# A change to a kernel

A Trainium2 kernel in Tile for eight cores. Each change is traced through the code before it is run; then its result is given, and at the end why.

## The inputs

From the reference program:

~~~python
kernel_name = 'mk_xattn_seq_d1_seqx_r4_68bafb'
~~~

The reference program's inputs, by name, type and shape, before any split over the cores:

~~~text
x: bfloat16 [8, 256, 256]
ctx_1024: bfloat16 [8, 77, 256]
L0_xattn_sa_wq: bfloat16 [256, 256]
L0_xattn_sa_bq: bfloat16 [256]
L0_xattn_sa_wk: bfloat16 [256, 256]
L0_xattn_sa_bk: bfloat16 [256]
L0_xattn_sa_wv: bfloat16 [256, 256]
L0_xattn_sa_bv: bfloat16 [256]
L0_xattn_sa_wo: bfloat16 [256, 256]
L0_xattn_sa_bo: bfloat16 [256]
L0_xattn_ca_wq: bfloat16 [256, 256]
L0_xattn_ca_bq: bfloat16 [256]
L0_xattn_ca_wk: bfloat16 [256, 256]
L0_xattn_ca_bk: bfloat16 [256]
L0_xattn_ca_wv: bfloat16 [256, 256]
L0_xattn_ca_bv: bfloat16 [256]
L0_xattn_ca_wo: bfloat16 [256, 256]
L0_xattn_ca_bo: bfloat16 [256]
L0_xattn_ln1_g: bfloat16 [256]
L0_xattn_ln1_b: bfloat16 [256]
L0_xattn_ln2_g: bfloat16 [256]
L0_xattn_ln2_b: bfloat16 [256]
L0_xattn_ln3_g: bfloat16 [256]
L0_xattn_ln3_b: bfloat16 [256]
L0_xattn_router_w: bfloat16 [256, 8]
L0_xattn_router_b: bfloat16 [8]
L0_xattn_e_w1: bfloat16 [8, 256, 1024]
L0_xattn_e_b1: bfloat16 [8, 1024]
L0_xattn_e_w2: bfloat16 [8, 1024, 256]
L0_xattn_e_b2: bfloat16 [8, 256]
~~~

## The kernel

This version passes the check below.

~~~python
import contextlib
import concourse.bass as bass
from concourse import mybir
F32 = mybir.dt.float32
BF16 = mybir.dt.bfloat16
U32 = mybir.dt.uint32
AF = mybir.ActivationFunctionType
ALU = mybir.AluOpType
P = 128
D = 256
H = 16
HD = 16
S = 256
SE = 77
E = 8
FF = 1024
PRE = "L0_xattn_"
LAG = 4
NF = 6
NY = 2
DIRECT = [0, 2, 2, 1, 1, 1, 1, 1]
WARM = 0.107
PE_SCALE = 0.62
def input_shard_spec():
    c = ("core_a", "core_b", "hbm")
    return {"x": (c, None, None), "ctx_1024": (c, None, None)}
def kernel(tc, ins, outs):
    nc = tc.nc
    W = {k[len(PRE):]: v for k, v in ins.items() if k.startswith(PRE)}
    out = outs[0]
    nc.scalar.preload_act_table_set("natural_log_exp_and_others")
    with contextlib.ExitStack() as es:
        cp = es.enter_context(tc.tile_pool(name="const", bufs=1))
        wp = es.enter_context(tc.tile_pool(name="work", bufs=2))
        ps = es.enter_context(tc.tile_pool(name="ps", bufs=2, space=bass.MemoryType.PSUM))
        def bank(tag, dt=F32):
            return ps.tile([P, 2048 // (4 if dt == F32 else 2)], dt, name=tag, tag=tag, bufs={"st": 4, "b": 3}[tag])
        wz = cp.tile([P, P], BF16, name="wz")
        with tc.high_priority():
            nc.vector.memset(wz[:], 0.0)
        wb = ps.tile([P, 512], F32, name="wb", tag="wb", bufs=1)
        def keep_warm():
            nc.tensor.matmul(wb[:, 0:P], lhsT=wz[:], rhs=wz[:], start=True, stop=True)
        wst, rows, bc = {}, {}, {}
        def load_w(n, eng):
            t = cp.tile([P, 2, D], BF16, name="w_" + n)
            eng.dma_start(out=t[:], in_=W[n][:, :].rearrange("(c p) n -> p c n", p=P))
            wst[n] = t
        def load_row(n, eng, width=D):
            t = cp.tile([1, width], BF16, name="row_" + n)
            eng.dma_start(out=t[:], in_=W[n][:].rearrange("(o d) -> o d", o=1))
            rows[n] = t
        def load_bc(n, eng):
            t = cp.tile([P, D], BF16, name="bc_" + n)
            eng.dma_start(out=t[:], in_=W[n][:].partition_broadcast(P))
            bc[n] = t
        ident = cp.tile([P, P], BF16, name="ident")
        mneg = cp.tile([P, 4, P], BF16, name="mneg")
        with tc.high_priority():
            nc.vector.memset(ident[:], 1.0)
            nc.gpsimd.affine_select(out=ident[:], in_=ident[:], pattern=[[1, P]], compare_op=ALU.is_equal,
                                    fill=0.0, base=0, channel_multiplier=-1)
            nc.vector.memset(mneg[:], 0.0)
            sel = nc.gpsimd.affine_select(out=mneg[:], in_=mneg[:], pattern=[[0, 4], [1, P]], compare_op=ALU.is_ge,
                                          fill=-1e30, base=0, channel_multiplier=-1)
        x_sb = [cp.tile([P, D], BF16, name=f"x{t}") for t in range(2)]
        ctx_sb = cp.tile([SE, D], BF16, name="ctx_sb")
        nc.sync.dma_start(out=x_sb[0][:], in_=ins["x"][0, 0:P, :])
        load_w("sa_wk", nc.sync)
        load_row("sa_bk", nc.scalar)
        load_row("sa_bq", nc.scalar)
        load_w("sa_wq", nc.sync)
        load_w("sa_wv", nc.sync)
        load_bc("sa_bv", nc.scalar)
        nc.sync.dma_start(out=x_sb[1][:], in_=ins["x"][0, P:S, :])
        load_w("sa_wo", nc.sync)
        load_bc("sa_bo", nc.scalar)
        load_bc("ln1_g", nc.scalar)
        load_bc("ln1_b", nc.scalar)
        load_w("ca_wk", nc.sync)
        load_w("ca_wv", nc.sync)
        load_w("ca_wq", nc.sync)
        load_w("ca_wo", nc.sync)
        with tc.issue_after(sel.ins):
            nc.gpsimd.dma_start(out=ctx_sb[:], in_=ins["ctx_1024"][0])
            load_row("ca_bk", nc.gpsimd)
            load_bc("ca_bv", nc.gpsimd)
            load_row("ca_bq", nc.gpsimd)
            load_bc("ca_bo", nc.gpsimd)
            load_bc("ln2_g", nc.gpsimd)
            load_bc("ln2_b", nc.gpsimd)
            b1r = cp.tile([64, P], BF16, name="b1r")
            nc.gpsimd.dma_start(out=b1r[:], in_=W["e_b1"][:, :].flatten().rearrange("(r p) -> r p", p=P))
        par = cp.tile([P, 2], F32, name="par")
        ones = cp.tile([1, P], BF16, name="ones")
        nc.vector.memset(ones[:], 1.0)
        eps = cp.tile([P, 1], F32, name="eps")
        nc.vector.memset(eps[:], 1e-5)
        onesf = cp.tile([P, P], F32, name="onesf")
        nc.vector.memset(onesf[:], 1.0)
        shift = cp.tile([P, 1], F32, name="shift")
        nc.vector.memset(shift[:], -25.0)
        nhalf = cp.tile([P, 1], F32, name="nhalf")
        nc.vector.memset(nhalf[:], -0.5)
        for q in range(2):
            nc.vector.reduce_sum(out=par[:, q:q + 1], in_=ident[:].rearrange("p (a b j) -> p b a j", b=2, j=HD)[:, q],
                                 axis=mybir.AxisListType.XY)
        parb = cp.tile([P, 2, 2 * P], F32, name="parb")
        for q in range(2):
            nc.vector.tensor_copy(out=parb[:, q, :], in_=par[:, q:q + 1].broadcast_to([P, 2 * P]))
        iota8 = cp.tile([P, E], F32, name="iota8")
        nc.gpsimd.iota(iota8[:], pattern=[[1, E]], base=0, channel_multiplier=0, allow_small_or_imprecise_dtypes=True)
        rw = cp.tile([P, 2, E], BF16, name="rw")
        nc.gpsimd.dma_start(out=rw[:], in_=W["router_w"][:, :].rearrange("(c p) n -> p c n", p=P))
        load_row("router_b", nc.gpsimd, E)
        eb2 = cp.tile([E, D], BF16, name="eb2")
        nc.gpsimd.dma_start(out=eb2[:], in_=W["e_b2"][:, :])
        load_bc("ln3_g", nc.gpsimd)
        load_bc("ln3_b", nc.gpsimd)
        w1, w2 = [], []
        for e in range(E):
            w1.append(cp.tile([P, 2, FF], BF16, name=f"w1_{e}"))
            w2.append(cp.tile([P, 8, D], BF16, name=f"w2_{e}"))
            nc.sync.dma_start(out=w1[e][:], in_=W["e_w1"][e].rearrange("(c p) n -> p c n", p=P))
            nc.sync.dma_start(out=w2[e][:], in_=W["e_w2"][e].rearrange("(c p) n -> p c n", p=P))
        def copy(eng, o, i):
            if eng is nc.scalar:
                nc.scalar.copy(out=o, in_=i)
            else:
                eng.tensor_copy(out=o, in_=i)
        def transpose_to(name, src, n, tag):
            dst = cp.tile([P, 2, n], BF16, name=name)
            pt = bank(tag, BF16)
            for c in range(2):
                nc.tensor.transpose(pt[:, c * P:c * P + n], src[:, c * P:(c + 1) * P], ident[0:n, 0:n])
            nc.vector.tensor_copy(out=dst[:], in_=pt[:, 0:2 * P].rearrange("p (c q) -> p c q", q=P)[:, :, 0:n])
            return dst
        def proj_T(w, b, n, tag):
            pq = bank(tag)
            for c in range(2):
                nc.tensor.matmul(pq[:, c * P:c * P + n], lhsT=b[:, c * P:(c + 1) * P], rhs=ones[:, 0:n], start=(c == 0), stop=False)
            def go(actT):
                for c in range(2):
                    for k in range(2):
                        nc.tensor.matmul(pq[:, c * P:c * P + n], lhsT=w[:, k, c * P:(c + 1) * P], rhs=actT[:, k, :],
                                         start=False, stop=(c == 1 and k == 1))
                return pq[:, 0:2 * P].rearrange("p (c q) -> p c q", q=P)
            return go
        def evac_q(name, pq):
            r = cp.tile([P, 2, 2, P], BF16, name=name)
            nc.vector.tensor_tensor(out=r[:].rearrange("p a c q -> p a (c q)"), in1=parb[:],
                                    in0=pq.rearrange("p c q -> p (c q)").unsqueeze(1).broadcast_to([P, 2, 2 * P]), op=ALU.mult)
            return r
        last = [None]
        def normalize(name, o3, sums):
            Osb = cp.tile([P, D], BF16, name=name)
            rs = wp.tile([P, H], F32, name="rs")
            nc.vector.reciprocal(out=rs[:], in_=o3[:, :, HD])
            nc.vector.tensor_tensor(out=Osb[:].rearrange("p (h j) -> p h j", j=HD), in0=o3[:, :, 0:HD],
                                    in1=rs[:].unsqueeze(2).broadcast_to([P, H, HD]), op=ALU.mult)
            if sums is not None:
                nc.vector.tensor_copy(out=sums, in_=o3[:, :, HD])
            return Osb
        def attention_max(name, Q, parts, tag):
            op = bank(tag)
            o3 = op[:, 0:H * (HD + 1)].rearrange("p (h j) -> p h j", j=HD + 1)
            tot = sum(nk for _, _, nk, _ in parts)
            for h in range(H):
                c, i, par_ = h // 8, (h % 8) // 2, h % 2
                st = bank("st")
                off = 0
                for KT, V, nk, masked in parts:
                    if masked:
                        nc.tensor.matmul(st[:, off:off + nk], lhsT=mneg[:, 0, :], rhs=ident[:, 0:nk], start=(off == 0), stop=False)
                    nc.tensor.matmul(st[:, off:off + nk], lhsT=Q[32 * i:32 * i + 32, par_, c, :], rhs=KT[32 * i:32 * i + 32, c, :],
                                     start=(off == 0 and not masked), stop=(off + nk == tot))
                    off += nk
                nm = wp.tile([P, 1], F32, name="nm")
                nc.vector.reduce_max(out=nm[:], in_=st[:, 0:tot], axis=mybir.AxisListType.X)
                nc.vector.tensor_scalar_mul(out=nm[:], in0=nm[:], scalar1=-0.25)
                pe = wp.tile([P, S], BF16, name="pe")
                last[0] = nc.scalar.activation(out=pe[:, 0:tot], in_=st[:, 0:tot], func=AF.Exp, bias=nm[:], scale=0.25)
                off = 0
                pts = []
                for KT, V, nk, masked in parts:
                    pt = bank("st", BF16)
                    nc.tensor.transpose(pt[0:nk, 0:P], pe[:, off:off + nk], ident[:])
                    pT = wp.tile([P, P], BF16, name="pTm", bufs=4)
                    nc.vector.tensor_copy(out=pT[0:nk, :], in_=pt[0:nk, 0:P])
                    pts.append(pT)
                    off += nk
                for j, (KT, V, nk, masked) in enumerate(parts):
                    nc.tensor.matmul(o3[:, h, :], lhsT=pts[j][0:nk, :], rhs=V[0:nk, h, :], start=(j == 0), stop=(j == len(parts) - 1))
            return normalize(name, o3, None)
        def layernorm(src, g, b, dst, on_pool=False):
            st = wp.tile([P, 6], F32, name="st")
            nc.vector.bn_stats(out=st[:], in_=src)
            mv = wp.tile([P, 2], F32, name="mv")
            nc.vector.bn_aggr(out=mv[:], in_=st[:])
            rstd = wp.tile([P, 1], F32, name="rstd")
            if on_pool:
                ve = wp.tile([P, 1], F32, name="ve")
                nc.vector.tensor_scalar_add(out=ve[:], in0=mv[:, 1:2], scalar1=1e-5)
                nc.gpsimd.tensor_tensor(out=rstd[:], in0=ve[:], in1=nhalf[:], op=ALU.pow)
            else:
                lv = wp.tile([P, 1], F32, name="lv")
                nc.scalar.activation(out=lv[:], in_=mv[:, 1:2], func=AF.Ln, bias=eps[:], scale=1.0)
                nc.scalar.activation(out=rstd[:], in_=lv[:], func=AF.Exp, scale=-0.5)
            t_ = wp.tile([P, D], F32, name="lnt")
            nc.vector.scalar_tensor_tensor(out=t_[:], in0=src, scalar=mv[:, 0:1], in1=g[:], op0=ALU.subtract, op1=ALU.mult)
            nc.vector.scalar_tensor_tensor(out=dst, in0=t_[:], scalar=rstd[:], in1=b[:], op0=ALU.mult, op1=ALU.add)
        def out_proj_ln(name, Osb, wo, bo, resid, g, b, tag, on_pool=False):
            OT = transpose_to(name + "_OT", Osb, P, tag)
            po = bank(tag)
            nc.tensor.matmul(po[:, 0:D], lhsT=ident[:], rhs=resid[:], start=True, stop=False)
            nc.tensor.matmul(po[:, 0:D], lhsT=ident[:], rhs=bo[:], start=False, stop=False)
            for c in range(2):
                nc.tensor.matmul(po[:, 0:D], lhsT=OT[:, c, :], rhs=wo[:, c, :], start=False, stop=(c == 1))
            dst = cp.tile([P, D], BF16, name=name)
            layernorm(po[:, 0:D], g, b, dst[:], on_pool)
            return dst
        sums = cp.tile([P, 4, H], F32, name="sums")
        def self_out(t, Osb, n=""):
            return out_proj_ln(f"x1_{t}{n}", Osb, wst["sa_wo"], bc["sa_bo"], x_sb[t], bc["ln1_g"], bc["ln1_b"], "b")
        def cross_q(t, x1, n=""):
            x1T = transpose_to(f"x1T{t}{n}", x1, P, "b")
            return evac_q(f"Qc{t}{n}", proj_T(wst["ca_wq"], rows["ca_bq"], P, "b")(x1T))
        def cross_out(t, x1, Ocb, n=""):
            return out_proj_ln(f"x2_{t}{n}", Ocb, wst["ca_wo"], bc["ca_bo"], x1, bc["ln2_g"], bc["ln2_b"], "b", on_pool=(t == 1))
        gd = cp.tile([P, 1], F32, name="gd")
        def load_gelu():
            g = nc.scalar.activation(out=gd[:], in_=eps[:], func=AF.Gelu)
            after_exps(g)
            last[0] = g
        def after_exps(a):
            tc.add_manual_dep(a.ins, last[0].ins.name,
                              mybir.DependencyInfo(mybir.DependencyClass.NoSync, mybir.DependencyReason.DATA),
                              reason="one activation table switch")
        PE, DVE, ACT, POOL = nc.tensor, nc.vector, nc.scalar, nc.gpsimd
        ROUTER = [DVE] * 3 + [ACT] + [DVE] * 7 + [ACT] + [DVE] * 6
        def router_steps(t, x2T, n=''):
            pl = bank("b")
            nc.tensor.matmul(pl[:, 0:E], lhsT=ones[:], rhs=rows["router_b"][:], start=True, stop=False)
            for c in range(2):
                nc.tensor.matmul(pl[:, 0:E], lhsT=x2T[:, c, :], rhs=rw[:, c, :], start=False, stop=(c == 1))
            yield
            f = {k: wp.tile([P, w], F32, name=k) for k, w in
                 dict(lg=8, m8=8, nm1=1, t8=8, d8=8, e8=8, s8=1, r8=1, fi=2, df=1, te=1, wa=2, c0=E).items()}
            i8 = wp.tile([P, 8], U32, name="i8")
            C = cp.tile([P, E], F32, name=f"C{t}{n}")
            Cb = wp.tile([P, E], BF16, name="Cb")
            nc.vector.tensor_copy(out=f["lg"][:], in_=pl[:, 0:E])
            yield
            nc.vector.max_with_indices(f["m8"][:], i8[:], f["lg"][:])
            yield
            nc.vector.tensor_scalar_mul(out=f["nm1"][:], in0=f["m8"][:, 0:1], scalar1=-0.5)
            yield
            after_exps(nc.scalar.activation(out=f["t8"][:], in_=f["m8"][:], func=AF.Tanh, bias=f["nm1"][:], scale=0.5))
            yield
            nc.vector.tensor_scalar(out=f["d8"][:], in0=f["t8"][:], scalar1=-1.0, scalar2=1.0, op0=ALU.mult, op1=ALU.add)
            yield
            nc.vector.reciprocal(out=f["d8"][:], in_=f["d8"][:])
            yield
            nc.vector.scalar_tensor_tensor(out=f["e8"][:], in0=f["t8"][:], scalar=1.0, in1=f["d8"][:], op0=ALU.add, op1=ALU.mult)
            yield
            nc.vector.reduce_sum(out=f["s8"][:], in_=f["e8"][:], axis=mybir.AxisListType.X)
            yield
            nc.vector.reciprocal(out=f["r8"][:], in_=f["s8"][:])
            yield
            nc.vector.tensor_copy(out=f["fi"][:], in_=i8[:, 0:2])
            yield
            nc.vector.tensor_scalar(out=f["df"][:], in0=f["e8"][:, 0:1], scalar1=f["e8"][:, 1:2], scalar2=f["r8"][:], op0=ALU.subtract, op1=ALU.mult)
            yield
            after_exps(nc.scalar.activation(out=f["te"][:], in_=f["df"][:], func=AF.Tanh, scale=0.5))
            yield
            nc.vector.tensor_scalar(out=f["wa"][:, 0:1], in0=f["te"][:], scalar1=0.5, scalar2=0.5, op0=ALU.mult, op1=ALU.add)
            yield
            nc.vector.tensor_scalar(out=f["wa"][:, 1:2], in0=f["te"][:], scalar1=-0.5, scalar2=0.5, op0=ALU.mult, op1=ALU.add)
            yield
            nc.vector.tensor_scalar(out=f["c0"][:], in0=iota8[:], scalar1=f["fi"][:, 0:1], scalar2=f["wa"][:, 0:1], op0=ALU.is_equal, op1=ALU.mult)
            yield
            nc.vector.tensor_scalar(out=C[:], in0=iota8[:], scalar1=f["fi"][:, 1:2], scalar2=f["wa"][:, 1:2], op0=ALU.is_equal, op1=ALU.mult)
            yield
            nc.vector.tensor_add(out=C[:], in0=C[:], in1=f["c0"][:])
            yield
            nc.vector.tensor_copy(out=Cb[:], in_=C[:])
            yield C, Cb
        def router(t, x2T, n=""):
            return list(router_steps(t, x2T, n))[-1]
        def acc_steps(t, x2, Cb, n=''):
            pt = bank("b", BF16)
            nc.tensor.transpose(pt[0:E, 0:P], Cb[:], ident[:])
            yield
            CT = cp.tile([E, P], BF16, name=f"CT{t}{n}")
            nc.vector.tensor_copy(out=CT[:], in_=pt[0:E, 0:P])
            yield
            pa = bank("b")
            nc.tensor.matmul(pa[:, 0:D], lhsT=ident[:], rhs=x2[:], start=True, stop=False)
            nc.tensor.matmul(pa[:, 0:D], lhsT=CT[:], rhs=eb2[:], start=False, stop=True)
            yield
            acc = cp.tile([P, D], F32, name=f"acc{t}{n}")
            nc.vector.tensor_copy(out=acc[:], in_=pa[:, 0:D])
            yield acc
        def acc_init(t, x2, Cb, n=''):
            return list(acc_steps(t, x2, Cb, n))[-1]
        def ffn1_steps(e, x2T, direct):
            hT = wp.tile([P, 8, P], BF16, name="hT", bufs=LAG + 3)
            pre = wp.tile([P, 8, P], BF16, name="pre", bufs=LAG + 3) if direct < 2 else None
            def mm(g):
                ph = bank("st")
                for k in range(4):
                    f = 4 * g + k
                    for c in range(2):
                        nc.tensor.matmul(ph[:, k * P:(k + 1) * P], lhsT=w1[e][:, c, f * P:(f + 1) * P],
                                         rhs=x2T[:, c, :], start=(c == 0), stop=(c == 1))
                return ph
            def evac(g, ph):
                if g >= 2 - direct:
                    for k in range(4):
                        f = 4 * g + k
                        after_exps(nc.scalar.activation(out=hT[:, f, :], in_=ph[:, k * P:(k + 1) * P], func=AF.Gelu,
                                                        bias=b1c[:, e * 8 + f:e * 8 + f + 1]))
                else:
                    nc.vector.tensor_tensor(out=pre[:, 4 * g:4 * g + 4, :], in0=ph[:].rearrange("p (k q) -> p k q", q=P),
                                            in1=b1c[:, e * 8 + 4 * g:e * 8 + 4 * g + 4].unsqueeze(2).broadcast_to([P, 4, P]), op=ALU.add)
            def gelu():
                m = 8 - 4 * direct
                if m:
                    after_exps(nc.scalar.activation(out=hT[:, 0:m, :], in_=pre[:, 0:m, :], func=AF.Gelu))
                return hT
            return mm, evac, gelu
        def ffn1(e, x2T, direct):
            mm, evac, gelu = ffn1_steps(e, x2T, direct)
            for g in range(2):
                evac(g, mm(g))
            return gelu()
        def ffn2_steps(e, acc, C, hT):
            py = bank("b")
            for f in range(8):
                nc.tensor.matmul(py[:, 0:D], lhsT=hT[:, f, :], rhs=w2[e][:, f, :], start=(f == 0), stop=(f == 7))
            yield
            if acc is None:
                acc, C = yield
            nc.vector.scalar_tensor_tensor(out=acc[:], in0=py[:, 0:D], scalar=C[:, e:e + 1], in1=acc[:],
                                           op0=ALU.mult, op1=ALU.add)
            yield
        def ffn2(e, acc, C, hT):
            for _ in ffn2_steps(e, acc, C, hT):
                pass
        dve_last = [None]
        tasks = {}
        val = {}
        def task(name, eng, dur, deps, fn, rank, acq=None, n=1, rel=None, at=0.0):
            tasks[name] = dict(eng=eng, dur=dur, deps=deps, fn=fn, rank=rank, acq=acq, n=n, rel=rel, at=at)
        def run_tasks():
            bufs = {"st": 4, "b": 3}
            freed = {k: [] for k in bufs}
            slots = {k: 0 for k in bufs}
            owned, end, free = {}, {}, {}
            todo = list(tasks)
            while todo:
                best = None
                for nm in todo:
                    k = tasks[nm]
                    if any(d not in end for d in k["deps"]):
                        continue
                    st = max([k["at"], free.get(k["eng"], 0.0)]
                             + [end[d] + (0.1 if tasks[d]["eng"] is k["eng"] else 0.2) for d in k["deps"]])
                    if k["acq"]:
                        need = slots[k["acq"]] + k["n"] - bufs[k["acq"]]
                        if any(freed[k["acq"]][i] is None for i in range(max(need, 0))):
                            continue
                        if need > 0:
                            st = max(st, max(freed[k["acq"]][:need]) + 0.15)
                    key = (st + 0.15 * k["rank"], k["rank"], nm)
                    if best is None or key < best[0]:
                        best = (key, nm, st)
                _, nm, st = best
                k = tasks[nm]
                todo.remove(nm)
                if k["acq"]:
                    owned[nm] = (k["acq"], slots[k["acq"]], k["n"])
                    slots[k["acq"]] += k["n"]
                    freed[k["acq"]] += [None] * k["n"]
                if k["eng"] is PE:
                    for _ in range(int((st - free.get(PE, 0.5) - 0.04) / WARM)):
                        keep_warm()
                val[nm] = k["fn"]()
                end[nm] = free[k["eng"]] = st + k["dur"] * (PE_SCALE if k["eng"] is PE else 1.0)
                if k["rel"]:
                    owner, j0, n = k["rel"] if isinstance(k["rel"], tuple) else (k["rel"], 0, None)
                    tag, i, own = owned[owner]
                    for j in range(j0, j0 + (n or own)):
                        freed[tag][i + j] = end[nm]
        def t_transpose(key, name, src, n, tag, rank, deps, at=0.0):
            def pe():
                pt = bank(tag, BF16)
                for c in range(2):
                    nc.tensor.transpose(pt[:, c * P:c * P + n], src()[:, c * P:(c + 1) * P], ident[0:n, 0:n])
                return pt
            def dve():
                dst = cp.tile([P, 2, n], BF16, name=name)
                dve_last[0] = nc.vector.tensor_copy(out=dst[:], in_=val[key + "_pe"][:, 0:2 * P].rearrange("p (c q) -> p c q", q=P)[:, :, 0:n])
                return dst
            task(key + "_pe", PE, 0.21, deps, pe, rank, acq=tag, at=at)
            task(key, DVE, 0.2, [key + "_pe"], dve, rank, rel=key + "_pe")
        def t_proj(key, wn, bn, n, tag, rank, xT, evac, dur, at=0.0, bias_at=0.0, bias_after=None):
            if bias_after is None:
                task(key + "_pe", PE, 0.64, [xT], lambda: proj_T(wst[wn], rows[bn], n, tag)(val[xT]), rank, acq=tag, at=at)
                task(key, DVE, dur, [key + "_pe"], lambda: evac(val[key + "_pe"]), rank, rel=key + "_pe")
                return
            task(key + "_b", PE, 0.22, bias_after, lambda: proj_T(wst[wn], rows[bn], n, tag), rank, acq=tag, at=bias_at)
            task(key + "_pe", PE, 0.43, [xT, key + "_b"], lambda: val[key + "_b"](val[xT]), rank, at=at)
            task(key, DVE, dur, [key + "_pe"], lambda: evac(val[key + "_pe"]), rank, rel=key + "_b")
        def t_kT(name, n):
            def go(pq):
                kt = cp.tile([P, 2, n], BF16, name=name)
                nc.vector.tensor_copy(out=kt[:], in_=pq[:, :, 0:n])
                return kt
            return go
        def t_v(key, name, wn, bn, n, tag, rank, xT, at=0.0, after=[]):
            def pe():
                pv = bank(tag)
                nc.tensor.matmul(pv[0:n, 0:D], lhsT=ident[:, 0:n], rhs=bc[bn][:], start=True, stop=False)
                for c in range(2):
                    nc.tensor.matmul(pv[0:n, 0:D], lhsT=val[xT][:, c, :], rhs=wst[wn][:, c, :], start=False, stop=(c == 1))
                return pv
            def dve():
                v = vt[name]
                nc.vector.tensor_copy(out=v[0:n, :, 0:HD], in_=val[key + "_pe"][0:n, 0:D].rearrange("p (h j) -> p h j", j=HD))
                return v
            task(key + "_pe", PE, 0.64, [xT] + after, pe, rank, acq=tag, at=at)
            task(key, DVE, 0.33, [key + "_pe"], dve, rank, rel=key + "_pe")
        vt = {}
        for name in ("V0", "V1", "Vc"):
            vt[name] = cp.tile([P, H, HD + 1], BF16, name=name)
            nc.vector.memset(vt[name][:, :, HD:HD + 1], 1.0)
        def t_scores(key, qk, kk, nk, rank, masked=None, causal=False, bias=None):
            def pe():
                st = val[masked + "a"] + val[masked + "b"] if masked else [bank("st") for i in range(4)]
                Q_, KT_ = val[qk], val[kk]
                for c in range(2):
                    for i in range(4):
                        nc.tensor.matmul(st[i][0:nk, c * 2 * P:(c + 1) * 2 * P], lhsT=KT_[32 * i:32 * i + 32, c, :],
                                         rhs=Q_[32 * i:32 * i + 32, :, c, :],
                                         start=not masked, stop=(c == 1 or not masked))
                return st
            def exp(i):
                pT = wp.tile([P, 4, P], BF16, name="pT", bufs=20)
                kw = {"bias": bias[0:nk, :]} if bias is not None else {}
                last[0] = nc.scalar.activation(out=pT[0:nk].rearrange("p t q -> p (t q)"), in_=val[key + "_s"][i][0:nk, :],
                                               func=AF.Exp, scale=0.25, **kw)
                return pT
            def mask(i):
                pT = val[f"{key}_e{i}"]
                nc.gpsimd.affine_select(out=pT[:], in_=pT[:], pattern=[[0, 4], [1, P]], compare_op=ALU.is_ge,
                                        fill=0.0, base=0, channel_multiplier=-1)
                return pT
            sk = key + "_s"
            if masked:
                task(sk, PE, 0.45, [qk, kk, masked + "b"], pe, rank)
            else:
                task(sk, PE, 0.45, [qk, kk], pe, rank, acq="st", n=4)
            for i in range(4):
                task(f"{key}_e{i}", ACT, 0.57 if bias is not None else 0.48, [sk] + ([f"{key}_e{i - 1}"] if i else []), lambda i=i: exp(i), rank,
                     rel=(masked + "ab"[i // 2], i % 2, 1) if masked else (sk, i, 1))
                if causal:
                    task(f"{key}_m{i}", POOL, 0.58, [f"{key}_e{i}"], lambda i=i: mask(i), rank)
            return [f"{key}_{'m' if causal else 'e'}{i}" for i in range(4)]
        def t_attn(key, name, parts, sl, tag, rank):
            def pe():
                op = bank(tag)
                o3 = op[:, 0:H * (HD + 1)].rearrange("p (h j) -> p h j", j=HD + 1)
                for i in range(4):
                    for cq in range(4):
                        h = 8 * (cq // 2) + 2 * i + cq % 2
                        for j, (e, v, nk) in enumerate(parts):
                            nc.tensor.matmul(o3[:, h, :], lhsT=val[e[i]][0:nk, cq, :], rhs=val[v][0:nk, h, :],
                                             start=(j == 0), stop=(j == len(parts) - 1))
                return o3
            task(key + "_pv", PE, 0.35 * len(parts), [d for e, v, nk in parts for d in e + [v]], pe, rank, acq=tag)
            task(key, DVE, 0.75, [key + "_pv"], lambda: normalize(name, val[key + "_pv"], sums[:, sl, :]), rank, rel=key + "_pv")
        def t_out(key, name, o, wn, bn, resid, rdep, g, b, tag, rank, on_pool):
            t_transpose(key + "_OT", name + "_OT", lambda: val[o], P, tag, rank, [o])
            def pe0():
                po = bank(tag)
                nc.tensor.matmul(po[:, 0:D], lhsT=ident[:], rhs=resid()[:], start=True, stop=False)
                nc.tensor.matmul(po[:, 0:D], lhsT=ident[:], rhs=bc[bn][:], start=False, stop=False)
                return po
            def pe1():
                for c in range(2):
                    nc.tensor.matmul(val[key + "_po"][:, 0:D], lhsT=val[key + "_OT"][:, c, :], rhs=wst[wn][:, c, :], start=False, stop=(c == 1))
            def stats():
                st = wp.tile([P, 6], F32, name="st")
                nc.vector.bn_stats(out=st[:], in_=val[key + "_po"][:, 0:D])
                mv = wp.tile([P, 2], F32, name="mv")
                nc.vector.bn_aggr(out=mv[:], in_=st[:])
                if on_pool:
                    ve = wp.tile([P, 1], F32, name="ve")
                    nc.vector.tensor_scalar_add(out=ve[:], in0=mv[:, 1:2], scalar1=1e-5)
                    return mv, ve
                return mv, None
            def rstd():
                mv, ve = val[key + "_st"]
                r = wp.tile([P, 1], F32, name="rstd")
                if on_pool:
                    nc.gpsimd.tensor_tensor(out=r[:], in0=ve[:], in1=nhalf[:], op=ALU.pow)
                else:
                    lv = wp.tile([P, 1], F32, name="lv")
                    nc.scalar.activation(out=lv[:], in_=mv[:, 1:2], func=AF.Ln, bias=eps[:], scale=1.0)
                    nc.scalar.activation(out=r[:], in_=lv[:], func=AF.Exp, scale=-0.5)
                return r
            def center():
                t_ = wp.tile([P, D], F32, name="lnt")
                nc.vector.scalar_tensor_tensor(out=t_[:], in0=val[key + "_po"][:, 0:D], scalar=val[key + "_st"][0][:, 0:1], in1=bc[g][:],
                                               op0=ALU.subtract, op1=ALU.mult)
                return t_
            def scale():
                dst = cp.tile([P, D], BF16, name=name)
                nc.vector.scalar_tensor_tensor(out=dst[:], in0=val[key + "_c"][:], scalar=val[key + "_r"][:], in1=bc[b][:], op0=ALU.mult, op1=ALU.add)
                return dst
            task(key + "_po", PE, 0.43, [key + "_OT_pe"] + rdep, pe0, rank, acq=tag)
            task(key + "_wo", PE, 0.43, [key + "_OT", key + "_po"], pe1, rank)
            task(key + "_st", DVE, 0.6, [key + "_wo"], stats, rank)
            task(key + "_r", POOL if on_pool else ACT, 0.5, [key + "_st"], rstd, rank)
            task(key + "_c", DVE, 0.4, [key + "_st"], center, rank, rel=key + "_po")
            task(key, DVE, 0.4, [key + "_c", key + "_r"], scale, rank)
        def t_masks(g):
            st = [bank("st") for i in range(2)]
            for i in range(2):
                nc.tensor.matmul(st[i][:], lhsT=ident[:], rhs=mneg[:].rearrange("p t q -> p (t q)"), start=True, stop=False)
            return st
        task("m0a", PE, 0.85, [], lambda: t_masks(0), 0, acq="st", n=2, at=2.3)
        task("m0b", PE, 0.85, ["m0a", "Q0_pe"], lambda: t_masks(1), 0, acq="st", n=2)
        for t in range(2):
            tag = "b"
            xk = f"xT{t}"
            t_transpose(xk, xk, lambda t=t: x_sb[t], P, tag, t, [], at=[2.4, 5.0][t])
            t_proj(f"K{t}", "sa_wk", "sa_bk", P, tag, t, xk, t_kT(f"KT{t}", P), 0.33, at=3.7, bias_at=2.6, bias_after=[xk + "_pe"] if t == 0 else None)
            t_proj(f"Q{t}", "sa_wq", "sa_bq", P, tag, t, xk, lambda pq, t=t: evac_q(f"Q{t}", pq), 0.6, at=4.4, bias_at=2.6, bias_after=[f"K{t}_b"] if t == 0 else None)
            t_v(f"V{t}", f"V{t}", "sa_wv", "sa_bv", P, tag, t, xk, at=4.8, after=["s00_s"] if t == 0 else [])
        t_transpose("cT", "cT", lambda: ctx_sb, SE, "b", 2, ["V1"], at=6.5)
        t_proj("Kc", "ca_wk", "ca_bk", SE, "b", 2, "cT", t_kT("KcT", SE), 0.23, at=7.0)
        t_v("Vc", "Vc", "ca_wv", "ca_bv", SE, "b", 2, "cT", at=7.5)
        s00 = t_scores("s00", "Q0", "K0", P, 0, masked="m0")
        s10 = t_scores("s10", "Q1", "K0", P, 1)
        s11 = t_scores("s11", "Q1", "K1", P, 1, causal=True)
        t_attn("o0", "O0", [(s00, "V0", P)], 0, "b", 0)
        t_attn("o1", "O1", [(s10, "V0", P), (s11, "V1", P)], 1, "b", 1)
        for t in range(2):
            tag = "b"
            t_out(f"x1_{t}", f"x1_{t}", f"o{t}", "sa_wo", "sa_bo", lambda t=t: x_sb[t], [], "ln1_g", "ln1_b", tag, t, False)
            t_transpose(f"x1T{t}", f"x1T{t}", lambda t=t: val[f"x1_{t}"], P, tag, t, [f"x1_{t}"])
            t_proj(f"Qc{t}", "ca_wq", "ca_bq", P, tag, t, f"x1T{t}", lambda pq, t=t: evac_q(f"Qc{t}", pq), 0.6)
            c = t_scores(f"c{t}", f"Qc{t}", "Kc", SE, t, bias=shift)
            t_attn(f"oc{t}", f"Oc{t}", [(c, "Vc", SE)], 2 + t, tag, t)
            t_out(f"x2_{t}", f"x2_{t}", f"oc{t}", "ca_wo", "ca_bo", lambda t=t: val[f"x1_{t}"], [], "ln2_g", "ln2_b", tag, t, t == 1)
            t_transpose(f"x2T{t}", f"x2T{t}", lambda t=t: val[f"x2_{t}"], P, tag, t, [f"x2_{t}"])
        def t_b1c():
            nc.vector.tensor_copy(out=b1c[:], in_=val["b1c_pe"][:, 0:64])
            return b1c
        def t_b1c_pe():
            tb = bank("b", BF16)
            nc.tensor.transpose(tb[:, 0:64], b1r[:], ident[0:64, 0:64])
            return tb
        task("b1c_pe", PE, 0.1, ["Vc"], t_b1c_pe, 2, acq="b", at=12.0)
        task("b1c", DVE, 0.13, ["b1c_pe"], t_b1c, 2, rel="b1c_pe")
        b1c = cp.tile([P, 64], F32, name="b1c")
        task("gelu", ACT, 1.4, [f"c1_e{i}" for i in range(4)], load_gelu, 0)
        def t_router(t):
            gen = []
            def first():
                gen.append(router_steps(t, val[f"x2T{t}"]))
                return next(gen[0])
            k = f"R{t}"
            task(k + "_pe", PE, 0.2, [f"x2T{t}"], first, 3, acq="b")
            prev = k + "_pe"
            for i, eng in enumerate(ROUTER):
                nm = k if i == len(ROUTER) - 1 else f"{k}_{i}"
                task(nm, eng, 0.2 if i == 1 or eng is ACT else 0.1, [prev] + (["gelu"] if eng is ACT else []), lambda: next(gen[0]),
                     3, rel=k + "_pe" if i == 0 else None)
                prev = nm
        def t_ffn1(e, direct):
            fs = []
            def mm(g):
                if g == 0:
                    fs.extend(ffn1_steps(e, val["x2T0"], direct))
                return fs[0](g)
            k = f"F{e}"
            for g in range(2):
                task(f"{k}_{g}pe", PE, 0.86, ["x2T0"] + ([f"{k}_0pe"] if g else []), lambda g=g: mm(g), 4, acq="st")
                act = g >= 2 - direct
                task(f"{k}_{g}", ACT if act else DVE, 1.0 if act else 0.6, [f"{k}_{g}pe", "b1c"] + (["gelu"] if act else []),
                     lambda g=g: fs[1](g, val[f"{k}_{g}pe"]), 4, rel=f"{k}_{g}pe")
            if direct < 2:
                task(k, ACT, 0.95 - 0.43 * direct, [f"{k}_0", "gelu"] + ([] if direct else [f"{k}_1"]), lambda: fs[2](), 4)
            else:
                task(k, PE, 0.0, [f"{k}_0", f"{k}_1"], lambda: fs[2](), 4)
        def t_acc(t):
            gen = []
            def first():
                gen.append(acc_steps(t, val[f"x2_{t}"], val[f"R{t}"][1]))
                return next(gen[0])
            k = f"A{t}"
            task(k + "_0", PE, 0.1, [f"R{t}"], first, 3, acq="b")
            task(k + "_1", DVE, 0.15, [k + "_0"], lambda: next(gen[0]), 3, rel=k + "_0")
            task(k + "_2", PE, 0.35, [k + "_1"], lambda: next(gen[0]), 3, acq="b")
            task(k, DVE, 0.35, [k + "_2"], lambda: next(gen[0]), 3, rel=k + "_2")
        def t_ffn2(e):
            gen = []
            def first():
                gen.append(ffn2_steps(e, None, None, val[f"F{e}"]))
                return next(gen[0])
            def second():
                next(gen[0])
                return gen[0].send((val["A0"], val["R0"][0]))
            k = f"Y{e}"
            task(k + "_pe", PE, 1.69, [f"F{e}", "A0"], first, 3, acq="b")
            task(k, DVE, 0.4, [k + "_pe", "A0"] + ([f"Y{e - 1}"] if e else []), second, 3, rel=k + "_pe")
        t_router(0)
        t_router(1)
        t_acc(0)
        for e in range(NY):
            t_ffn2(e)
        for e in range(NF):
            t_ffn1(e, DIRECT[e])
        with tc.manual_schedule(engines={mybir.EngineType.PE, mybir.EngineType.DVE, mybir.EngineType.Activation}):
            run_tasks()
        Q, KT, V = [val["Q0"], val["Q1"]], [val["K0"], val["K1"]], [val["V0"], val["V1"]]
        kc, vc = val["Kc"], val["Vc"]
        x2_0, x2_1, x2T0, x2T1 = (val[k] for k in ("x2_0", "x2_1", "x2T0", "x2T1"))
        R0, R1 = val["R0"], val["R1"]
        def check_sums():
            s64 = sums[:].rearrange("p a h -> p (a h)")
            ok1 = cp.tile([P, 4 * H], F32, name="ok1")
            nc.vector.tensor_scalar(out=ok1[:], in0=s64, scalar1=1e-30, scalar2=None, op0=ALU.is_ge)
            ok2 = cp.tile([P, 4 * H], F32, name="ok2")
            nc.vector.scalar_tensor_tensor(out=ok2[:], in0=s64, scalar=1e28, in1=ok1[:], op0=ALU.is_le, op1=ALU.mult)
            okp = cp.tile([P, 1], F32, name="okp")
            nc.vector.reduce_sum(out=okp[:], in_=ok2[:], axis=mybir.AxisListType.X)
            okt = bank("b")
            nc.tensor.matmul(okt[:, 0:1], lhsT=onesf[:], rhs=okp[:], start=True, stop=True)
            fl = cp.tile([P, 8], F32, name="fl")
            nc.vector.tensor_scalar(out=fl[:], in0=okt[:, 0:1].broadcast_to([P, 8]), scalar1=float(P * 4 * H), scalar2=None, op0=ALU.is_equal)
            fla = cp.tile([P, 8, 8], F32, name="fla")
            with tc.collective(replica_groups=[list(range(8))], shared_outs=[fla[:]], sems=1) as cc:
                (recv,) = cc.sems
                cc.remote_dma_broadcast_einops(fla[:], fl[:], remote_sem=recv, repeat="R p f -> S p R f")
                cc.wait_inc(recv, 16, acquire=[fla[:]])
            fls = cp.tile([1, 1], F32, name="fls")
            nc.vector.reduce_sum(out=fls[:], in_=fla[0:1, :, 0], axis=mybir.AxisListType.X)
            fli = cp.tile([1, 1], mybir.dt.int32, name="fli")
            nc.vector.tensor_copy(out=fli[:], in_=fls[:])
            return fli
        def finish(t, acc, n=""):
            mine = cp.tile([P, D], BF16, name=f"mine{t}{n}")
            layernorm(acc[:], bc["ln3_g"], bc["ln3_b"], mine[:], on_pool=True)
            every = cp.tile([P, 8, D], BF16, name=f"every{t}{n}")
            with tc.collective(replica_groups=[list(range(8))], shared_outs=[every[:]], sems=1) as cc:
                (recv,) = cc.sems
                cc.remote_dma_broadcast_einops(every[:], mine[:], remote_sem=recv, repeat="R p f -> S p R f")
                cc.wait_inc(recv, 16, acquire=[every[:]])
            nc.sync.dma_start(out=out[:, t * P:(t + 1) * P, :].rearrange("r p d -> p r d"), in_=every[:])
        def moe(x2, x2T, R, n="", hook=None, done=(), acc0=(None, None), ny=0):
            items = [(e, t) for t in range(2) for e in range(E)]
            acc = list(acc0)
            hs = dict(done)
            for k in range(len(items) + LAG):
                if hook:
                    hook(k)
                if k < len(items) and k not in hs:
                    e, t = items[k]
                    hs[k] = ffn1(e, x2T[t], 1 if k < 6 else 0)
                j = k - LAG
                if j >= ny:
                    e, t = items[j]
                    if acc[t] is None:
                        acc[t] = acc_init(t, x2[t], R[t][1], n)
                    ffn2(e, acc[t], R[t][0], hs.pop(j))
                    if e == E - 1:
                        finish(t, acc[t], n)
        flag = {}
        def hook(k):
            if k == 7:
                with tc.issue_after(dve_last[0].ins):
                    flag["i"] = check_sums()
            if k == 2 * E:
                flag["v"] = nc.values_load(flag["i"][0:1, 0:1], min_val=0, max_val=8)
        moe([x2_0, x2_1], [x2T0, x2T1], [R0, R1], hook=hook, done={e: val[f"F{e}"] for e in range(NF)}, acc0=(val["A0"], None), ny=NY)
        with tc.If(flag["v"] < 8, preferred_fallthrough_block=False):
            x2s, x2Ts, Rs = [], [], []
            for t in range(2):
                b_ = "b"
                o = attention_max(f"O{t}f", Q[t], [(KT[u], V[u], P, u == t) for u in range(t + 1)], b_)
                x1 = self_out(t, o, "f")
                o = attention_max(f"Oc{t}f", cross_q(t, x1, "f"), [(kc, vc, SE, False)], b_)
                x2s.append(cross_out(t, x1, o, "f"))
                x2Ts.append(transpose_to(f"x2T{t}f", x2s[t], P, b_))
            load_gelu()
            moe(x2s, x2Ts, [router(t, x2Ts[t], "f") for t in range(2)], "f")
~~~

## The check

Each version is built for the chip and then run in the instruction-level simulator with its race detector on. The run must end, and the outputs must be finite and agree with the reference within bounds. A version can fail by a data race, a semaphore race, a deadlock, NaN or inf, wrong values, a read of memory that it has not written, or a refusal by the build. The simulator fills memory that was never written with NaN and refuses most reads of bytes that still belong to an earlier tile. Tile gives a tile its slot at its first write; tiles of one tag take their slots in the order in which the code first writes them, while other ready work may be reordered; a deadlock over slots is found when the kernel is built.

## Change 1, to the kernel above

~~~diff
--- before.py
+++ after.py
@@ -111,12 +111,13 @@
         iota8 = cp.tile([P, E], F32, name="iota8")
         nc.gpsimd.iota(iota8[:], pattern=[[1, E]], base=0, channel_multiplier=0, allow_small_or_imprecise_dtypes=True)
         rw = cp.tile([P, 2, E], BF16, name="rw")
-        nc.gpsimd.dma_start(out=rw[:], in_=W["router_w"][:, :].rearrange("(c p) n -> p c n", p=P))
-        load_row("router_b", nc.gpsimd, E)
         eb2 = cp.tile([E, D], BF16, name="eb2")
-        nc.gpsimd.dma_start(out=eb2[:], in_=W["e_b2"][:, :])
-        load_bc("ln3_g", nc.gpsimd)
-        load_bc("ln3_b", nc.gpsimd)
+        def late_loads():
+            nc.gpsimd.dma_start(out=rw[:], in_=W["router_w"][:, :].rearrange("(c p) n -> p c n", p=P))
+            load_row("router_b", nc.gpsimd, E)
+            nc.gpsimd.dma_start(out=eb2[:], in_=W["e_b2"][:, :])
+            load_bc("ln3_g", nc.gpsimd)
+            load_bc("ln3_b", nc.gpsimd)
         w1, w2 = [], []
         for e in range(E):
             w1.append(cp.tile([P, 2, FF], BF16, name=f"w1_{e}"))
@@ -154,10 +155,8 @@
         last = [None]
         def normalize(name, o3, sums):
             Osb = cp.tile([P, D], BF16, name=name)
-            rs = wp.tile([P, H], F32, name="rs")
-            nc.vector.reciprocal(out=rs[:], in_=o3[:, :, HD])
             nc.vector.tensor_tensor(out=Osb[:].rearrange("p (h j) -> p h j", j=HD), in0=o3[:, :, 0:HD],
-                                    in1=rs[:].unsqueeze(2).broadcast_to([P, H, HD]), op=ALU.mult)
+                                    in1=o3[:, :, HD:HD + 1].broadcast_to([P, H, HD]), op=ALU.divide)
             if sums is not None:
                 nc.vector.tensor_copy(out=sums, in_=o3[:, :, HD])
             return Osb
@@ -435,15 +434,15 @@
         for name in ("V0", "V1", "Vc"):
             vt[name] = cp.tile([P, H, HD + 1], BF16, name=name)
             nc.vector.memset(vt[name][:, :, HD:HD + 1], 1.0)
-        def t_scores(key, qk, kk, nk, rank, masked=None, causal=False, bias=None):
+        def t_scores(key, qk, kk, nk, rank, banks=None, on_pe=(), on_pool=(), bias=None):
             def pe():
-                st = val[masked + "a"] + val[masked + "b"] if masked else [bank("st") for i in range(4)]
+                st = val[banks] if banks else [bank("st") for i in range(4)]
                 Q_, KT_ = val[qk], val[kk]
                 for c in range(2):
                     for i in range(4):
                         nc.tensor.matmul(st[i][0:nk, c * 2 * P:(c + 1) * 2 * P], lhsT=KT_[32 * i:32 * i + 32, c, :],
                                          rhs=Q_[32 * i:32 * i + 32, :, c, :],
-                                         start=not masked, stop=(c == 1 or not masked))
+                                         start=i not in on_pe, stop=(c == 1 or i not in on_pe))
                 return st
             def exp(i):
                 pT = wp.tile([P, 4, P], BF16, name="pT", bufs=20)
@@ -453,20 +452,20 @@
                 return pT
             def mask(i):
                 pT = val[f"{key}_e{i}"]
-                nc.gpsimd.affine_select(out=pT[:], in_=pT[:], pattern=[[0, 4], [1, P]], compare_op=ALU.is_ge,
-                                        fill=0.0, base=0, channel_multiplier=-1)
+                a = nc.gpsimd.affine_select(out=pT[:], in_=pT[:], pattern=[[0, 4], [1, P]], compare_op=ALU.is_ge,
+                                            fill=0.0, base=0, channel_multiplier=-1)
+                if key == "s00" and i == on_pool[-1]:
+                    with tc.issue_after(a.ins):
+                        late_loads()
                 return pT
             sk = key + "_s"
-            if masked:
-                task(sk, PE, 0.45, [qk, kk, masked + "b"], pe, rank)
-            else:
-                task(sk, PE, 0.45, [qk, kk], pe, rank, acq="st", n=4)
+            task(sk, PE, 0.45, [qk, kk] + ([banks] if banks else []), pe, rank, acq=None if banks else "st", n=4)
             for i in range(4):
                 task(f"{key}_e{i}", ACT, 0.57 if bias is not None else 0.48, [sk] + ([f"{key}_e{i - 1}"] if i else []), lambda i=i: exp(i), rank,
-                     rel=(masked + "ab"[i // 2], i % 2, 1) if masked else (sk, i, 1))
-                if causal:
+                     rel=(banks or sk, i, 1))
+                if i in on_pool:
                     task(f"{key}_m{i}", POOL, 0.58, [f"{key}_e{i}"], lambda i=i: mask(i), rank)
-            return [f"{key}_{'m' if causal else 'e'}{i}" for i in range(4)]
+            return [f"{key}_{'m' if i in on_pool else 'e'}{i}" for i in range(4)]
         def t_attn(key, name, parts, sl, tag, rank):
             def pe():
                 op = bank(tag)
@@ -478,7 +477,7 @@
                             nc.tensor.matmul(o3[:, h, :], lhsT=val[e[i]][0:nk, cq, :], rhs=val[v][0:nk, h, :],
                                              start=(j == 0), stop=(j == len(parts) - 1))
                 return o3
-            task(key + "_pv", PE, 0.35 * len(parts), [d for e, v, nk in parts for d in e + [v]], pe, rank, acq=tag)
+            task(key + "_pv", PE, 0.62 * len(parts), [d for e, v, nk in parts for d in e + [v]], pe, rank, acq=tag)
             task(key, DVE, 0.75, [key + "_pv"], lambda: normalize(name, val[key + "_pv"], sums[:, sl, :]), rank, rel=key + "_pv")
         def t_out(key, name, o, wn, bn, resid, rdep, g, b, tag, rank, on_pool):
             t_transpose(key + "_OT", name + "_OT", lambda: val[o], P, tag, rank, [o])
@@ -525,33 +524,32 @@
             task(key + "_r", POOL if on_pool else ACT, 0.5, [key + "_st"], rstd, rank)
             task(key + "_c", DVE, 0.4, [key + "_st"], center, rank, rel=key + "_po")
             task(key, DVE, 0.4, [key + "_c", key + "_r"], scale, rank)
-        def t_masks(g):
-            st = [bank("st") for i in range(2)]
-            for i in range(2):
+        def t_masks():
+            st = [bank("st") for i in range(4)]
+            for i in range(2, 4):
                 nc.tensor.matmul(st[i][:], lhsT=ident[:], rhs=mneg[:].rearrange("p t q -> p (t q)"), start=True, stop=False)
             return st
-        task("m0a", PE, 0.85, [], lambda: t_masks(0), 0, acq="st", n=2, at=2.3)
-        task("m0b", PE, 0.85, ["m0a", "Q0_pe"], lambda: t_masks(1), 0, acq="st", n=2)
+        task("m0", PE, 0.85, ["Q0_pe"], t_masks, 0, acq="st", n=4)
         for t in range(2):
             tag = "b"
             xk = f"xT{t}"
             t_transpose(xk, xk, lambda t=t: x_sb[t], P, tag, t, [], at=[2.4, 5.0][t])
-            t_proj(f"K{t}", "sa_wk", "sa_bk", P, tag, t, xk, t_kT(f"KT{t}", P), 0.33, at=3.7, bias_at=2.6, bias_after=[xk + "_pe"] if t == 0 else None)
-            t_proj(f"Q{t}", "sa_wq", "sa_bq", P, tag, t, xk, lambda pq, t=t: evac_q(f"Q{t}", pq), 0.6, at=4.4, bias_at=2.6, bias_after=[f"K{t}_b"] if t == 0 else None)
+            t_proj(f"K{t}", "sa_wk", "sa_bk", P, tag, t, xk, t_kT(f"KT{t}", P), 0.33, at=3.2, bias_at=2.6, bias_after=[xk + "_pe"] if t == 0 else None)
+            t_proj(f"Q{t}", "sa_wq", "sa_bq", P, tag, t, xk, lambda pq, t=t: evac_q(f"Q{t}", pq), 0.6, at=3.8, bias_at=2.6, bias_after=[f"K{t}_b"] if t == 0 else None)
             t_v(f"V{t}", f"V{t}", "sa_wv", "sa_bv", P, tag, t, xk, at=4.8, after=["s00_s"] if t == 0 else [])
         t_transpose("cT", "cT", lambda: ctx_sb, SE, "b", 2, ["V1"], at=6.5)
         t_proj("Kc", "ca_wk", "ca_bk", SE, "b", 2, "cT", t_kT("KcT", SE), 0.23, at=7.0)
         t_v("Vc", "Vc", "ca_wv", "ca_bv", SE, "b", 2, "cT", at=7.5)
-        s00 = t_scores("s00", "Q0", "K0", P, 0, masked="m0")
+        s00 = t_scores("s00", "Q0", "K0", P, 0, banks="m0", on_pe=(2, 3), on_pool=(0, 1))
         s10 = t_scores("s10", "Q1", "K0", P, 1)
-        s11 = t_scores("s11", "Q1", "K1", P, 1, causal=True)
+        s11 = t_scores("s11", "Q1", "K1", P, 1, on_pool=range(4))
         t_attn("o0", "O0", [(s00, "V0", P)], 0, "b", 0)
         t_attn("o1", "O1", [(s10, "V0", P), (s11, "V1", P)], 1, "b", 1)
         for t in range(2):
             tag = "b"
             t_out(f"x1_{t}", f"x1_{t}", f"o{t}", "sa_wo", "sa_bo", lambda t=t: x_sb[t], [], "ln1_g", "ln1_b", tag, t, False)
             t_transpose(f"x1T{t}", f"x1T{t}", lambda t=t: val[f"x1_{t}"], P, tag, t, [f"x1_{t}"])
-            t_proj(f"Qc{t}", "ca_wq", "ca_bq", P, tag, t, f"x1T{t}", lambda pq, t=t: evac_q(f"Qc{t}", pq), 0.6)
+            t_proj(f"Qc{t}", "ca_wq", "ca_bq", P, tag, t, f"x1T{t}", lambda pq, t=t: evac_q(f"Qc{t}", pq), 0.6, bias_after=[f"x1_{t}_wo"] if t == 0 else None)
             c = t_scores(f"c{t}", f"Qc{t}", "Kc", SE, t, bias=shift)
             t_attn(f"oc{t}", f"Oc{t}", [(c, "Vc", SE)], 2 + t, tag, t)
             t_out(f"x2_{t}", f"x2_{t}", f"oc{t}", "ca_wo", "ca_bo", lambda t=t: val[f"x1_{t}"], [], "ln2_g", "ln2_b", tag, t, t == 1)
~~~

### Trace

1. Hunks in order.
 - `late_loads()` wraps five Pool DMAs: `rw`, `rows["router_b"]`, `eb2`, `bc["ln3_g"]`, `bc["ln3_b"]`.
 - `normalize` drops `rs` and its reciprocal. One `tensor_tensor` now divides `o3[:, :, 0:HD]` by `o3[:, :, HD:HD + 1]`.
 - `t_scores` takes `banks`, `on_pe`, `on_pool`; start and stop become per bank.
 - `mask` calls `late_loads()` for `s00`.
 - `_pv` duration goes from 0.35 to 0.62 per part.
 - `t_masks` makes four `st` tiles and writes only 2 and 3; task `m0` replaces `m0a`/`m0b`.
 - K and Q `at` values drop to 3.2 and 3.8.
 - `Qc0` gets `bias_after=["x1_0_wo"]`, so it takes a `b` bank early.

2. Late loads: are the bytes written before their first reader in code order? `key == "s00" and i == on_pool[-1]` gives i = 1, task `s00_m1`. The readers are `router_steps` (`rw`, `router_b`), `acc_steps` (`eb2`) and `finish` (`ln3`). `R0_pe` needs `x2T0`, which goes back through `o0_pv`, whose deps list `s00_m1`. So `rows["router_b"]` exists under that name when looked up, and the DMAs are traced earlier. `issue_after(a.ins)` only adds an edge on Pool behind the affine_select. Closed.

3. Score banks: does any bank lose its partial sum? For i = 2, 3 the mask matmul writes all 512 columns with `start=True`, and both c = 0 and c = 1 use `start=False`, so they add. For i = 0, 1, c = 0 starts on columns 0-255 and c = 1 starts on 256-511. The second start clears the bank's bits but not its data, as the Trainium skill's PSUM page says, and nothing accumulates later in those columns. The values hold.

4. Tiles 0 and 1 of `m0` get their first write in `s00_s`, after 2 and 3. Can another `st` tile come between? `s10_s` needs `freed["st"][0..3]`, which only the `s00` exps set through `rel=(banks or sk, i, 1)`. `m0` is in `owned` with n = 4. No tile comes between.

5. Masks on Pool for i = 0, 1: `pT` is `[P, 4, P]` in SBUF, key on the partition, query last, with 0 filled where query < key. `s00` returns `m0, m1, e2, e3` names, and `o0_pv` waits on all four. Correct.

6. The divide. Where do its operands live? `t_attn` has `op = bank(tag)`, and `bank` draws from `ps`, the PSUM pool; `o3` is a view of it. Thus `in0=o3[:, :, 0:HD]` and `in1=o3[:, :, HD:HD + 1].broadcast_to(...)` are both tensor inputs from PSUM. Before the change `in1` was `rs`, in SBUF. The Trainium skill's PSUM page states that a VectorE instruction may take at most one tensor input from PSUM; given two, the second reads as zeros. The pointer-scalar exemption does not apply, since `in1` varies over the 16 heads along the free dimension. This is an operand combination the hardware does not allow. If built and executed as the chip does, every quotient is x/0, giving inf or NaN in `Osb`; `sums` is copied separately and would not flag it. It is first traced in task `o0`.

7. Does `Qc0_b` holding a `b` bank stall `run_tasks`? There are three `b` slots; index s needs `freed[0..s-3]`. With PE durations times 0.62:
 - `xT0_pe` 2.40-2.53 (index 0), `K0_b` (1), `Q0_b` (2), `Q0_pe` 3.80-4.07, `Q0` ends 4.867.
 - `s00_s` 5.067-5.346, `V0_pe` 5.446-5.842 (3; key 5.446 against 5.496 for `xT1_pe`), `xT1_pe` ends 5.973 (4).
 - `K1_pe`, `Q1_pe`, `V1_pe` end 7.169, 7.566, 7.963 (5, 6, 7). The `s00` exps end 7.766.
 - `o0_pv` 7.966-8.350 (8). DVE: `V1` key 8.516 beats `o0` key 8.550, so `V1` ends 8.696 and `o0` ends 9.446.
 - `cT_pe` 8.896-9.026 (9); `cT` ends 9.646.
 - `x1_0_OT_pe` 9.646-9.776 (10); `x1_0_po` 9.876-10.143 (11).

8. Continuing: `x1_0_OT` ends 10.176, so `x1_0_wo` has key 10.376, against `Kc_pe` at 10.143 + 0.30 = 10.443. `x1_0_wo` goes first and ends 10.643. `Qc0_b` has key 10.743 against `Kc_pe` 10.943, so `Qc0_b` takes index 12. `Kc_pe` takes 13 and ends 11.276.
 - `x1_0_st` ends 11.443; `x1_0_c` ends 11.943 and frees index 11.
 - `Vc_pe` can start at 12.093, key 12.393, index 14.
 - `x1_0` starts 12.343, ends 12.743, so `x1T0_pe` has key 12.943.
 `Vc_pe` is taken first. `x1T0_pe` then wants index 15 and needs `freed[12]`, which only `Qc0` sets (`rel=key + "_b"`). `Qc0` needs `Qc0_pe`, which needs `x1T0`. That is a cycle in the Python planner.

9. What does the planner do? Every later `b` task also needs `freed[12]`, so `best` stays None and `_, nm, st = best` raises while the kernel is being traced. No program is produced. This is a build that stops, not a run that hangs. It rests on a margin of 0.067 in step 8, but the arithmetic is deterministic.

10. Order of the two. Task `o0` calls `normalize` with key 8.696, well before the planner runs dry at about index 15. If the builder checks operands as instructions are traced, the two-PSUM divide is met first. If that check comes later, the planner's exception stops the build anyway.

11. Weighing. The loads, score banks and masks hold. Two faults remain, both on the build's path: a VectorE instruction with two PSUM tensor inputs, traced at `o0`, and a planner left without a candidate after `Vc_pe`. The printed lines do not show whether the builder checks operand memory; without such a check the second fault still ends the build, though it could be named a deadlock over slots. Forecast: the build refuses the kernel, with the PSUM operands of the divide the first cause.

Verdict before the run: the build refuses it (chance of passing: 7 in 100).

### Result

The version was refused by the build.

~~~text
AssertionError: tensor_tensor: in0 and in1 cannot both be in PSUM; an instruction reads at most one non-scalar input from PSUM (copy one to SBUF first)
~~~

## Trying a fix

Step 6: `in0` and `in1` in the message are the two `o3` views in `normalize`, both from the PSUM pool. The divisor must lie in SBUF, where `sums` already goes. Steps 7 to 9: `Qc0_b` must not take its bank before `x1T0_pe`.

~~~diff
--- before.py
+++ after.py
@@ -156,8 +156,10 @@
         def normalize(name, o3, sums):
             Osb = cp.tile([P, D], BF16, name=name)
+            if sums is None:
+                rs = wp.tile([P, H], F32, name="rs")
+                sums = rs[:]
+            nc.vector.tensor_copy(out=sums, in_=o3[:, :, HD])
             nc.vector.tensor_tensor(out=Osb[:].rearrange("p (h j) -> p h j", j=HD), in0=o3[:, :, 0:HD],
-                                    in1=o3[:, :, HD:HD + 1].broadcast_to([P, H, HD]), op=ALU.divide)
-            if sums is not None:
-                nc.vector.tensor_copy(out=sums, in_=o3[:, :, HD])
+                                    in1=sums.unsqueeze(2).broadcast_to([P, H, HD]), op=ALU.divide)
             return Osb
         def attention_max(name, Q, parts, tag):
@@ -550,5 +552,5 @@
             t_out(f"x1_{t}", f"x1_{t}", f"o{t}", "sa_wo", "sa_bo", lambda t=t: x_sb[t], [], "ln1_g", "ln1_b", tag, t, False)
             t_transpose(f"x1T{t}", f"x1T{t}", lambda t=t: val[f"x1_{t}"], P, tag, t, [f"x1_{t}"])
-            t_proj(f"Qc{t}", "ca_wq", "ca_bq", P, tag, t, f"x1T{t}", lambda pq, t=t: evac_q(f"Qc{t}", pq), 0.6, bias_after=[f"x1_{t}_wo"] if t == 0 else None)
+            t_proj(f"Qc{t}", "ca_wq", "ca_bq", P, tag, t, f"x1T{t}", lambda pq, t=t: evac_q(f"Qc{t}", pq), 0.6, bias_after=[f"x1T{t}_pe"] if t == 0 else None)
             c = t_scores(f"c{t}", f"Qc{t}", "Kc", SE, t, bias=shift)
             t_attn(f"oc{t}", f"Oc{t}", [(c, "Vc", SE)], 2 + t, tag, t)
~~~

The divide now reads one PSUM input and an SBUF divisor, in the fallback too. `Qc0_b` takes its bank only after `x1T0_pe` holds one, so the path to `Qc0` needs no further `b` bank and the planner's cycle is gone. The risks left are the untried `ALU.divide` in `tensor_tensor` and the shifted planner order: `c1_s` must still precede the `F1` banks, which it likely does by some 3 units. Chance of passing: 80 in 100.

The patched version stopped with an error in the simulator.

~~~text
concourse.bass_interp.WorkerFailure: Worker process crashed during simulation: 1 (exit code 1), 2 (exit code 1), 3 (exit code 1), 4 (exit code 1), 5 (exit code 1), 6 (exit code 1), 7 (exit code 1), 8 (exit code 1)
Worker 1 raised NotImplementedError: DVE TensorTensor wait:S[DVE_88]>=24 out=[dt.bfloat16@O0_361_set:[[256, 128], [1, 256]]] in=[dt.float32@b_343_set:[[512, 128], [17, 16], [1, 16]], dt.float32@sums_215_set:[[64, 128], [1, 16], [0, 16]]] op=AluOpType.divide  update:S[DVE_88]++1 layer=timed_kernel: divide has no VectorE implementation on trn2 (neuron-cc rejects it); use GpSimd
(The other workers' errors are in this exception's `raised`, and on stderr.)
~~~

### A second try, on top of the first

The run shows the first fault gone: the build passed, and the message now lists `sums` in SBUF as the second input. The patch fell short, because the divide itself was a second fault hidden by the first. On all eight workers the simulation ended; worker 1 names the VectorE `TensorTensor` that writes `O0`, with `op=AluOpType.divide`, which has no VectorE implementation on trn2. It comes from the change's `op=ALU.divide` in `normalize`. The message's advice, GpSimd, does not serve here: `in0` is `o3` in PSUM, which GpSimd cannot access. This repair forms the quotient from VectorE operations that exist: a reciprocal of the 16 sums into the SBUF tile `rs`, then a multiply. Only the divide's lines are given up; late loads, split masks and early biases stay.

~~~diff
--- before.py
+++ after.py
@@ -156,10 +156,10 @@
         def normalize(name, o3, sums):
             Osb = cp.tile([P, D], BF16, name=name)
-            if sums is None:
-                rs = wp.tile([P, H], F32, name="rs")
-                sums = rs[:]
-            nc.vector.tensor_copy(out=sums, in_=o3[:, :, HD])
+            rs = wp.tile([P, H], F32, name="rs")
+            nc.vector.reciprocal(out=rs[:], in_=o3[:, :, HD])
             nc.vector.tensor_tensor(out=Osb[:].rearrange("p (h j) -> p h j", j=HD), in0=o3[:, :, 0:HD],
-                                    in1=sums.unsqueeze(2).broadcast_to([P, H, HD]), op=ALU.divide)
+                                    in1=rs[:].unsqueeze(2).broadcast_to([P, H, HD]), op=ALU.mult)
+            if sums is not None:
+                nc.vector.tensor_copy(out=sums, in_=o3[:, :, HD])
             return Osb
         def attention_max(name, Q, parts, tag):
~~~

`normalize` again uses the reciprocal and multiply of the passing version, with one PSUM input each, and it held the kernel's only `ALU.divide`. The planner and the slot assignment already passed the build in the first try, and task durations do not change. What remains is whatever the simulator would meet after `O0`: values from the two unmasked banks, the Pool masks and the late loads, all of which the trace found sound. Chance of passing: 93 in 100.

The patched version passed the check.

The check passed, so the simulator met no further fault; nothing was run on a chip. With this patch `normalize` has neither the operand fault nor the missing operation, and the single-instruction quotient is given up. "The divisor must lie in SBUF" is too strong for the operand rule: a copy of either input to SBUF meets it, as the build's message says. "must not take its bank before `x1T0_pe`" is too strong: with at most one other `b` bank taken in between, `x1T0_pe` still gets its slot. "early biases stay" is loose for `Qc0_b`, moved behind `x1T0_pe`. No run tested that edit alone.

## Why change 1 failed

The rule that decides the refusal is the limit of one tensor input from PSUM for a VectorE instruction, given by the message and by the Trainium skill's PSUM page. The divisor differs per head along the free dimension, so it is a tensor input and no pointer scalar.

The first try showed a second fault behind it, in the same line: by the simulator's message, division of two tensors is not an operation that VectorE has on trn2. Moving the divisor to SBUF therefore could not be enough.

Before the change two instructions avoided both rules. `nc.vector.reciprocal(out=rs[:], in_=o3[:, :, HD])` has one PSUM input and leaves its result in `rs`, an SBUF tile of `wp`. The multiply then reads only `o3` from PSUM, and multiplication is an operation that VectorE has.

On a chip. The build refuses this version, so no program exists and nothing reaches a chip.

The trace in hindsight. The forecast was right. Step 6 decided it: it traced `o3` to `ps` and applied the one-PSUM-input limit. Its forecast of x/0 in every quotient assumed a divide that VectorE does not have on trn2.

Step 10 left open whether operands are checked while instructions are traced; the result settles that the builder refuses this pair. Step 6 looked at where the operands live, and no step asked whether VectorE can divide. The first try did raise that as a risk and still kept the divide.

The planner running dry, in steps 7 to 9, was never reached in a run of the change as given: the refusal came first, and the margin of 0.067 stays untested. The patched version does not have that form of it. Its bias waits on `x1T{t}_pe` for t = 0, so the transpose takes its `b` slot before the bias bank is held.

To carry over. When a VectorE `tensor_tensor` is rewritten to drop an intermediate tile, trace both tensor inputs back to their pools: a value copied or inverted into SBUF may be what kept the instruction to one PSUM input. Then check that the engine has the new operation at all.
